# First version of a raw-semaphore kernel: RK4 FitzHugh-Nagumo scan in 16-step blocks, with the FP4 gated FFN and RMS norm of the previous block interleaved on the same engines

A Trainium2 kernel in raw Bass, reviewed for correctness before it was run.

## The reference

~~~python
import numpy as np
import jax
import jax.numpy as jnp
def _softmax(x, axis=-1):
    return jax.nn.softmax(x, axis=axis)
def _gelu(x):
    return jax.nn.gelu(x, approximate=True)
def _silu(x):
    return jax.nn.silu(x)
def _sigmoid(x):
    return jax.nn.sigmoid(x)
def _layernorm(x, axis=-1, eps=1e-05):
    m = jnp.mean(x, axis=axis, keepdims=True)
    v = jnp.var(x, axis=axis, keepdims=True)
    return (x - m) / jnp.sqrt(v + eps)
def _scatter_add(tgt, idx, src, axis=0):
    return tgt.at[idx].add(src)
def _segment_sum(src, seg, n):
    return jax.ops.segment_sum(src, seg, n)
kernel_name = 'mk_adaln_ffn_d1_seqx_r4_bbe53a'
def setup_inputs(seed: int=0):
    np.random.seed(seed)
    _w = jnp.asarray
    def _rec_inputs():
        import jax
        import jax.numpy as jnp
        _rk = jax.random.key(seed)
        x = 8.748e-05 + 1 * jax.random.normal(jax.random.fold_in(_rk, 1), (8, 256, 512), jnp.float32)
        _lenS = 256 - jax.random.randint(jax.random.fold_in(_rk, 7), (8,), 0, max(1, 256 // 4) + 1, jnp.int32)
        _lenS2 = 256 - jax.random.randint(jax.random.fold_in(_rk, 8), (8,), 0, max(1, 256 // 4) + 1, jnp.int32)
        cond_2048 = -9.80646e-05 + 1.00041 * jax.random.normal(jax.random.fold_in(_rk, 11), (8, 512), jnp.float32)
        return (x, cond_2048)
    x, cond_2048 = _rec_inputs()
    def _L0_cond_setup():
        import jax, jax.numpy as jnp
        import numpy as np
        DT = 0.01
        EPSILON = 0.08
        ALPHA = 0.7
        BETA = 0.8
        CLAMP = 20.0
        B, T, N = (64, 128, 512)
        def _derivative(q, p, drive, coupling, bias):
            i_couple = jnp.tanh(q) @ coupling.T
            dq = q - q ** 3 / 3.0 - p + drive + i_couple + bias
            dp = EPSILON * (q + ALPHA - BETA * p)
            return (dq, dp)
        def _rk4_step(q, p, drive, coupling, bias):
            dq1, dp1 = _derivative(q, p, drive, coupling, bias)
            dq2, dp2 = _derivative(q + 0.5 * DT * dq1, p + 0.5 * DT * dp1, drive, coupling, bias)
            dq3, dp3 = _derivative(q + 0.5 * DT * dq2, p + 0.5 * DT * dp2, drive, coupling, bias)
            dq4, dp4 = _derivative(q + DT * dq3, p + DT * dp3, drive, coupling, bias)
            q_next = q + DT / 6.0 * (dq1 + 2 * dq2 + 2 * dq3 + dq4)
            p_next = p + DT / 6.0 * (dp1 + 2 * dp2 + 2 * dp3 + dp4)
            q_next = jnp.clip(q_next, -CLAMP, CLAMP)
            p_next = jnp.clip(p_next, -CLAMP, CLAMP)
            return (q_next, p_next)
        key = jax.random.key(seed)
        k1, k2, k3, k4 = jax.random.split(key, 4)
        return {'q0': jax.random.normal(k1, (B, N), dtype=jnp.float32), 'p0': jax.random.normal(k2, (B, N), dtype=jnp.float32), 'input_drive_seq': jax.random.normal(k3, (B, T, N), dtype=jnp.float32), 'coupling': jax.random.normal(k4, (N, N), dtype=jnp.float32) * 0.01, 'bias': jnp.zeros((N,), dtype=jnp.float32)}
    _L0_cond_all = _L0_cond_setup()
    _L0_cond_in = {k: v for k, v in _L0_cond_all.items() if k in ('coupling', 'bias')}
    del _L0_cond_all
    def _L0_ffn_setup():
        import jax, jax.numpy as jnp
        import numpy as np
        _FP4_LUT = jnp.array([0.0, 0.5, 1.0, 1.5, 2.0, 3.0, 4.0, 6.0, -0.0, -0.5, -1.0, -1.5, -2.0, -3.0, -4.0, -6.0], dtype=jnp.float32)
        GROUP_SIZE = 128
        EPS = 1e-06
        def _dequant_fp4(packed_i32, scales_f16, group_size):
            out_f, in_p = packed_i32.shape
            w = packed_i32.astype(jnp.uint32)
            shifts = jnp.arange(8, dtype=jnp.uint32) * 4
            nib = w[:, :, None] >> shifts & jnp.uint32(15)
            vals = _FP4_LUT[nib.astype(jnp.int32)].reshape(out_f, in_p * 8)
            s = scales_f16.astype(jnp.float32).T
            s_full = jnp.repeat(s, group_size, axis=1)
            return vals * s_full
        key = jax.random.key(seed)
        k1, k2, k3, k4, k5 = jax.random.split(key, 5)
        B, S, H, I = (4, 512, 512, 1408)
        x = jax.random.normal(k1, (B, S, H), dtype=jnp.float32)
        gate_up_packed = jax.random.randint(k2, (2 * I, H // 8), 0, 2147483647, dtype=jnp.int32)
        gate_up_scales = jax.random.uniform(k3, (H // GROUP_SIZE, 2 * I), dtype=jnp.float32).astype(jnp.float16)
        down_packed = jax.random.randint(k4, (H, I // 8), 0, 2147483647, dtype=jnp.int32)
        down_scales = jax.random.uniform(k5, (I // GROUP_SIZE, H), dtype=jnp.float32).astype(jnp.float16)
        return {'x': x, 'gate_up_packed': gate_up_packed, 'gate_up_scales': gate_up_scales, 'down_packed': down_packed, 'down_scales': down_scales}
    _L0_ffn_all = _L0_ffn_setup()
    _L0_ffn_in = {k: v for k, v in _L0_ffn_all.items() if k in ('gate_up_packed', 'gate_up_scales', 'down_packed', 'down_scales')}
    del _L0_ffn_all
    return {'x': x, 'cond_2048': cond_2048, 'L0_cond_coupling': _L0_cond_in['coupling'], 'L0_cond_bias': _L0_cond_in['bias'], 'L0_ffn_gate_up_packed': _L0_ffn_in['gate_up_packed'], 'L0_ffn_gate_up_scales': _L0_ffn_in['gate_up_scales'], 'L0_ffn_down_packed': _L0_ffn_in['down_packed'], 'L0_ffn_down_scales': _L0_ffn_in['down_scales']}
def reference(x, cond_2048, L0_cond_coupling, L0_cond_bias, L0_ffn_gate_up_packed, L0_ffn_gate_up_scales, L0_ffn_down_packed, L0_ffn_down_scales):
    import jax
    import jax.numpy as jnp
    def _L0_cond_ref(q0, p0, input_drive_seq, coupling, bias):
        import jax, jax.numpy as jnp
        import numpy as np
        DT = 0.01
        EPSILON = 0.08
        ALPHA = 0.7
        BETA = 0.8
        CLAMP = 20.0
        B, T, N = (64, 128, 512)
        def _derivative(q, p, drive, coupling, bias):
            i_couple = jnp.tanh(q) @ coupling.T
            dq = q - q ** 3 / 3.0 - p + drive + i_couple + bias
            dp = EPSILON * (q + ALPHA - BETA * p)
            return (dq, dp)
        def _rk4_step(q, p, drive, coupling, bias):
            dq1, dp1 = _derivative(q, p, drive, coupling, bias)
            dq2, dp2 = _derivative(q + 0.5 * DT * dq1, p + 0.5 * DT * dp1, drive, coupling, bias)
            dq3, dp3 = _derivative(q + 0.5 * DT * dq2, p + 0.5 * DT * dp2, drive, coupling, bias)
            dq4, dp4 = _derivative(q + DT * dq3, p + DT * dp3, drive, coupling, bias)
            q_next = q + DT / 6.0 * (dq1 + 2 * dq2 + 2 * dq3 + dq4)
            p_next = p + DT / 6.0 * (dp1 + 2 * dp2 + 2 * dp3 + dp4)
            q_next = jnp.clip(q_next, -CLAMP, CLAMP)
            p_next = jnp.clip(p_next, -CLAMP, CLAMP)
            return (q_next, p_next)
        drive_tbn = jnp.swapaxes(input_drive_seq, 0, 1)
        def scan_fn(carry, drive):
            q, p = carry
            q, p = _rk4_step(q, p, drive, coupling, bias)
            return ((q, p), q)
        (_, _), q_trace_tbn = jax.lax.scan(scan_fn, (q0, p0), drive_tbn)
        return jnp.swapaxes(q_trace_tbn, 0, 1)
    def _L0_ffn_ref(x, gate_up_packed, gate_up_scales, down_packed, down_scales):
        import jax, jax.numpy as jnp
        import numpy as np
        _FP4_LUT = jnp.array([0.0, 0.5, 1.0, 1.5, 2.0, 3.0, 4.0, 6.0, -0.0, -0.5, -1.0, -1.5, -2.0, -3.0, -4.0, -6.0], dtype=jnp.float32)
        GROUP_SIZE = 128
        EPS = 1e-06
        def _dequant_fp4(packed_i32, scales_f16, group_size):
            out_f, in_p = packed_i32.shape
            w = packed_i32.astype(jnp.uint32)
            shifts = jnp.arange(8, dtype=jnp.uint32) * 4
            nib = w[:, :, None] >> shifts & jnp.uint32(15)
            vals = _FP4_LUT[nib.astype(jnp.int32)].reshape(out_f, in_p * 8)
            s = scales_f16.astype(jnp.float32).T
            s_full = jnp.repeat(s, group_size, axis=1)
            return vals * s_full
        I = gate_up_packed.shape[0] // 2
        w_gu = _dequant_fp4(gate_up_packed, gate_up_scales, GROUP_SIZE)
        w_down = _dequant_fp4(down_packed, down_scales, GROUP_SIZE)
        gate_up = jnp.einsum('bsh,oh->bso', x, w_gu)
        gate, up = (gate_up[..., :I], gate_up[..., I:])
        h = jax.nn.silu(gate) * up
        y = jnp.einsum('bsi,hi->bsh', h, w_down)
        rms = jnp.sqrt(jnp.mean(y * y, axis=-1, keepdims=True) + EPS)
        return y / rms
    x = x + _L0_ffn_ref(_L0_cond_ref(cond_2048, cond_2048, x, L0_cond_coupling, L0_cond_bias), L0_ffn_gate_up_packed, L0_ffn_gate_up_scales, L0_ffn_down_packed, L0_ffn_down_scales)
    return x
_drawn_inputs = setup_inputs
def setup_inputs(seed=0):
    import zlib
    import numpy as np
    out = dict(_drawn_inputs(seed))
    spreads = {'L0_cond_bias': (0.0, 0.1)}
    factors = {}
    for name, (base, spread) in spreads.items():
        noise = np.random.default_rng([zlib.crc32(name.encode()), seed]).standard_normal(out[name].shape)
        drawn = base * np.exp(spread * noise) if base else spread * noise
        out[name] = jnp.asarray(drawn.astype(out[name].dtype))
    for name, factor in factors.items():
        out[name] = (out[name] * factor).astype(out[name].dtype)
    return out
~~~

## The kernel

A first version; none has passed the check yet.

The kernel keeps the recurrent scan on the critical path and hides the FFN of the preceding 128 tokens in the gaps of its 64 RK4 stages. Each stage sums a split-fp16 tanh-coupling matmul with a cubic-plus-linear term prepared by VectorE and GpSimd. FP4 weights are unpacked once by bit moves into fp16 high and low parts held in SBUF. A static schedule spreads the FFN matmuls over the stages, semaphores are cleared after every block, and an epilogue handles the last 128 tokens.

~~~python
from contextlib import ExitStack
import numpy as np
import concourse.bass as bass
from concourse import mybir
F32 = mybir.dt.float32
F16 = mybir.dt.float16
I32 = mybir.dt.int32
ALU = mybir.AluOpType
ACT = mybir.ActivationFunctionType
AX = mybir.AxisListType
B, T, N = 8, 256, 512
I = 1408
P = 128
KT = N // P
CB = KT * B
STEPS = 16
BLOCKS = T // STEPS
STAGES = 4 * STEPS
TOK = STEPS * B
UNITS = I // P
UW = 2 * KT * P + N
DT, EPSILON, ALPHA, BETA, CLAMP = 0.01, 0.08, 0.7, 0.8, 20.0
S = 65536.0
CH = DT / 2
AH = CH * EPSILON
COEF = [CH, 2 * CH, CH / 3]
STAGE_COEF = [0, 0, 1, 2]
def linear_parts():
    r, p, q1, q2, q3, q4, one = np.eye(7)
    a, b = AH, BETA
    p2 = p + a * (q1 + ALPHA * one - b * p)
    p3 = p + a * (q2 + ALPHA * one - b * p2)
    p4 = p + 2 * a * (q3 + ALPHA * one - b * p3)
    p_next = (-p + p2 + 2 * p3 + p4 + a * (q4 + ALPHA * one - b * p4)) / 3
    return np.stack([q1 + CH * (r - p), q1 + CH * (r - p2), q1 + 2 * CH * (r - p3),
                     (-q1 + q2 + 2 * q3 + q4 + CH * (r - p4)) / 3, p_next])
LINEAR = linear_parts()
ROWS = len(LINEAR)
BY_R, BY_P, BY_Q1, BY_Q2, BY_Q3, BY_Q4, BY_ONE = range(7)
CUBE = [-COEF[STAGE_COEF[i]] / (3 * S * S) for i in range(4)]
SHIFT = [(COEF[STAGE_COEF[i]] + LINEAR[i, BY_Q1 + i]) / CUBE[i] for i in range(4)]
W_SCALE = 64.0
H_SCALE = 2.0 ** -9
Y_SCALE = W_SCALE * H_SCALE
FP4_BITS = 2.0 ** 14
EPS = 1e-6
FFN_FIRST, FFN_LAST = 4, 56
def ffn_schedule():
    order = []
    for u in range(UNITS + 1):
        if u < UNITS:
            order += [("gate_up", u, j, 1.0) for j in range(6 * KT)]
        if u >= 1:
            order += [("down", u - 1, j, N / P) for j in range(3)]
    total = sum(c for *_, c in order)
    at, done, spent = [[] for _ in range(STAGES)], {}, 0.0
    for kind, u, j, cost in order:
        s = FFN_FIRST + int(spent / total * (FFN_LAST + 1 - FFN_FIRST))
        if kind == "gate_up" and j == 6 * KT - 1:
            done[u] = s
        if kind == "down":
            s = max(s, done[u] + 5)
        at[s].append((kind, u, j))
        spent += cost
    return at, done
PE_AT, GATE_UP_AT = ffn_schedule()
LAST_DOWN = max(s for s in range(STAGES) if PE_AT[s])
def program(nc, x, drive, cond_t, coupling_t, bias_t, packed, scales, out):
    ctx = ExitStack()
    def sb(name, shape, dt=F32):
        return ctx.enter_context(nc.sbuf_tensor(name, shape, dt))
    def sem(name):
        return ctx.enter_context(nc.semaphore(name))
    with ctx:
        coup = sb("coup", [P, KT, N])
        wscan = sb("wscan", [P, 3, 2, KT, N], F16)
        hist = sb("hist", [P, KT, STEPS, B])
        q_raw = sb("q_raw", [P, KT, B])
        q_stage = [sb(f"q_stage{i}", [P, KT, B]) for i in (2, 3, 4)]
        p_state = sb("p_state", [P, KT, B])
        p_sum = sb("p_sum", [P, KT, B])
        th = sb("th", [P, KT, 2, B], F16)
        t32 = sb("t32", [P, KT, B])
        q_sq = sb("q_sq", [P, KT, B])
        q_cub = sb("q_cub", [P, KT, B])
        by = {n: sb(f"by_{n}", [P, ROWS, KT, B]) for n in ("drive", "p", "q1", "q2", "q3", "one")}
        term = sb("term", [P, ROWS, KT, B])
        sum_r = sb("sum_r", [P, ROWS, KT, B])
        sum_p = sb("sum_p", [P, ROWS, KT, B])
        sum_q1 = sb("sum_q1", [P, ROWS, KT, B])
        sum_q2 = sb("sum_q2", [P, ROWS, KT, B])
        sum_q3 = sb("sum_q3", [P, ROWS, KT, B])
        bias = sb("bias", [P, KT])
        bias_s = sb("bias_s", [P, KT, B])
        dr = sb("dr", [P, STEPS, KT, B])
        wffn = sb("wffn", [P, UNITS, 2, UW], F16)
        raw = [sb(f"raw{i}", [P, UW], I32) for i in range(2)]
        sc = [sb(f"sc{i}", [P, UW], F16) for i in range(2)]
        nib = sb("nib", [P, UW], I32)
        nib2 = sb("nib2", [P, UW], I32)
        w32 = sb("w32", [P, UW])
        shift = sb("shift", [P, 1], I32)
        xh = sb("xh", [P, KT, TOK], F16)
        xl = sb("xl", [P, KT, TOK], F16)
        silu = [sb(f"silu{i}", [P, TOK]) for i in range(2)]
        h32 = [sb(f"h32_{i}", [P, TOK]) for i in range(2)]
        hh = [sb(f"hh{i}", [P, TOK], F16) for i in range(2)]
        hl = [sb(f"hl{i}", [P, TOK], F16) for i in range(2)]
        junk = sb("junk", [P, N])
        sumsq = sb("sumsq", [P, 1])
        meansq = sb("meansq", [P, 1])
        rinv = sb("rinv", [P, 1])
        mhalf = sb("mhalf", [P, 1])
        xres = sb("xres", [P, N])
        osb = sb("osb", [P, N])
        HALF = 256
        scan_ps = ctx.enter_context(nc.psum_tensor("scan_ps", [P, 4 * HALF], F32))
        gu_ps = [ctx.enter_context(nc.psum_tensor(f"gu_ps{i}", [P, 512], F32)) for i in range(2)]
        y_ps = ctx.enter_context(nc.psum_tensor("y_ps", [P, N], F32))
        prod = scan_ps[:, 0:2 * HALF].rearrange("p (h r) -> p h r", h=2)
        local_ps = scan_ps[:, 2 * HALF:2 * HALF + CB].rearrange("p (c b) -> p c b", b=B)
        three = scan_ps[:, 0:3 * HALF].rearrange("p (k r) -> p r k", k=3)[:, 0:CB, :]
        three = three.rearrange("p (c b) k -> p c b k", b=B)
        stored = sem("stored")
        loaded = sem("loaded")
        raw_in = [sem(f"raw_in{i}") for i in range(2)]
        scan_in = sem("scan_in")
        names = ["q_ready", "tanh_hi", "tanh_32", "tanh_lo", "products", "squared", "cubed", "local_in",
                 "clipped", "pool_local", "pool_link", "dve_link", "p_ready", "r_read", "drive_hi", "drive_lo",
                 "xh_ready", "xl_ready", "gu_ready", "silu_ready", "h32_ready", "hh_ready", "hl_ready", "down_done",
                 "y_ready", "sumsq_ready", "rinv_ready", "out_ready", "xres_in", "osb_free", "dequant",
                 "dq_nib", "dq_w32", "dq_hi", "dq_lo"]
        sems = {n: sem(n) for n in names}
        first_num = min(s.num for s in sems.values())
        last_num = max(s.num for s in sems.values())
        assert last_num - first_num == len(names) - 1
        q_ready, tanh_hi, tanh_32, tanh_lo = (sems[n] for n in names[0:4])
        products, squared, cubed, local_in = (sems[n] for n in names[4:8])
        clipped, pool_local, pool_link, dve_link, p_ready, r_read, drive_hi, drive_lo = (
            sems[n] for n in names[8:16])
        xh_ready, xl_ready, gu_ready, silu_ready, h32_ready, hh_ready, hl_ready, down_done = (
            sems[n] for n in names[16:24])
        y_ready, sumsq_ready, rinv_ready, out_ready, xres_in, osb_free = (sems[n] for n in names[24:30])
        dq_nib, dq_w32, dq_hi, dq_lo = (sems[n] for n in names[31:35])
        def end_of_block():
            nc.gpsimd.sem_clear(range(first_num, last_num + 1))
            nc.all_engine_barrier()
        def gate_up(pe, u, j):
            half, r = divmod(j, 3 * KT)
            kt, which = divmod(r, 3)
            part, tokens = ((0, xh), (0, xl), (1, xh))[which]
            col = (half * KT + kt) * P
            if j == 0 and u >= 2:
                pe.wait_ge(h32_ready, u - 1)
            i = nc.tensor.matmul(gu_ps[u % 2][:, half * P:(half + 1) * P], wffn[:, u, part, col:col + P],
                                 tokens[:, kt, :], start=(r == 0), stop=(r == 3 * KT - 1))
            if j == 6 * KT - 1:
                i.then_inc(gu_ready, 1)
        def down(pe, u, j):
            if j == 0:
                pe.wait_ge(hl_ready, u + 1)
            part, h = ((0, hh), (0, hl), (1, hh))[j]
            i = nc.tensor.matmul(y_ps[:, :], h[u % 2][:, :], wffn[:, u, part, 2 * KT * P:UW],
                                 start=(u == 0 and j == 0), stop=(u == UNITS - 1 and j == 2))
            if j == 2:
                i.then_inc(down_done, 1)
        def ffn_silu(act, u):
            act.wait_ge(gu_ready, u + 1)
            if u >= 2:
                act.wait_ge(h32_ready, u - 1)
            nc.scalar.activation(silu[u % 2][:, :], gu_ps[u % 2][:, 0:P], ACT.Silu,
                                 scale=1.0 / W_SCALE).then_inc(silu_ready, 1)
        def ffn_h32(dve, u):
            dve.wait_ge(silu_ready, u + 1)
            if u >= 2:
                dve.wait_ge(hl_ready, u - 1)
            nc.vector.scalar_tensor_tensor(h32[u % 2][:, :], gu_ps[u % 2][:, P:2 * P], H_SCALE / W_SCALE,
                                           silu[u % 2][:, :], ALU.mult, ALU.mult).then_inc(h32_ready, 1)
        def ffn_hh(act, u):
            act.wait_ge(h32_ready, u + 1)
            if u >= 2:
                act.wait_ge(down_done, u - 1)
            nc.scalar.activation(hh[u % 2][:, :], h32[u % 2][:, :], ACT.Copy).then_inc(hh_ready, 1)
        def ffn_hl(dve, u):
            dve.wait_ge(hh_ready, u + 1)
            nc.vector.tensor_tensor(hl[u % 2][:, :], h32[u % 2][:, :], hh[u % 2][:, :],
                                    ALU.subtract).then_inc(hl_ready, 1)
        def hist_high(act, c):
            nc.scalar.activation(xh[:, c, :], hist[:, c].rearrange("p t b -> p (t b)"), ACT.Copy,
                                 scale=1.0 / S).then_inc(xh_ready, 1)
        def hist_low(dve, c):
            dve.wait_ge(xh_ready, c + 1)
            nc.vector.scalar_tensor_tensor(xl[:, c, :], hist[:, c].rearrange("p t b -> p (t b)"), 1.0 / S,
                                           xh[:, c, :], ALU.mult, ALU.subtract).then_inc(xl_ready, 1)
        def norm_sum(act):
            act.wait_ge(down_done, UNITS)
            nc.scalar.activation(junk[:, :], y_ps[:, :], ACT.Square,
                                 accum_out=sumsq[:, 0:1]).then_inc(sumsq_ready, 1)
        def norm_root(pool):
            pool.wait_ge(sumsq_ready, 1)
            nc.gpsimd.tensor_scalar(meansq[:, :], sumsq[:, :], 1.0 / N, EPS * Y_SCALE * Y_SCALE,
                                    ALU.mult, ALU.add).then_inc(rinv_ready, 1)
            pool.wait_ge(rinv_ready, 1)
            nc.gpsimd.tensor_tensor(rinv[:, :], meansq[:, :], mhalf[:, :], ALU.pow).then_inc(rinv_ready, 1)
        def norm_out(dve, n):
            if n == 0:
                dve.wait_ge(rinv_ready, 2)
                dve.wait_ge(xres_in, 16)
                dve.wait_ge(osb_free, 1)
            c = slice(n * P, (n + 1) * P)
            nc.vector.scalar_tensor_tensor(osb[:, c], y_ps[:, c], rinv[:, 0:1], xres[:, c],
                                           ALU.mult, ALU.add).then_inc(out_ready, 1)
        def sp_residual(sp, k):
            sp.wait_ge(stored, 16)
            sp.sem_inc(stored, -16)
            sp.sem_inc(osb_free, 1)
            sp.dma_start(xres[:, :], x_rows(x, k)).then_inc(xres_in, 16)
        def sp_store(sp, k):
            sp.wait_ge(out_ready, KT)
            sp.dma_start(x_rows(out, k), osb[:, :]).then_inc(stored, 16)
        def x_rows(ap, k):
            return ap.rearrange("b (k t) n -> k t b n", t=STEPS)[k]
        with nc.Block() as block:
            @block.sync
            def _(sp):
                sp.dma_start(coup[:, :, :], coupling_t).then_inc(scan_in, 16)
                sp.dma_start(q_raw[:, :, :], cond_t).then_inc(scan_in, 16)
                sp.dma_start(bias[:, :], bias_t).then_inc(scan_in, 16)
                sp.dma_start(dr[:, 0:8, :, :], drive[0]).then_inc(loaded, 16)
                for u in range(UNITS):
                    if u >= 2:
                        sp.wait_ge(dq_lo, u - 1)
                    words = packed[u].unsqueeze(1)
                    sp.dma_start(raw[u % 2][:, :], words.to_broadcast([P // 8, 8, UW])).then_inc(raw_in[u % 2], 16)
                    sp.dma_start(sc[u % 2][:, :], scales[u:u + 1, :].to_broadcast([P, UW])).then_inc(raw_in[u % 2], 16)
                sp.wait_ge(loaded, 16)
            @block.gpsimd
            def _(pool):
                nc.gpsimd.iota(shift[:, :], [[0, 1]], base=0, channel_multiplier=1).then_inc(pool_link, 1)
                for name, column, scale in (("drive", BY_R, S), ("p", BY_P, 1.0), ("q1", BY_Q1, 1.0),
                                            ("q2", BY_Q2, 1.0), ("q3", BY_Q3, 1.0)):
                    for row in range(ROWS):
                        nc.gpsimd.memset(by[name][:, row], float(LINEAR[row, column] * scale))
                nc.gpsimd.memset(mhalf[:, :], -0.5)
            @block.scalar
            def _(act):
                nc.scalar.preload_act_table(ACT.Silu)
                act.wait_ge(scan_in, 48)
                for n, coef in enumerate(COEF):
                    nc.scalar.activation(wscan[:, n, 0], coup[:, :, :], ACT.Copy,
                                         scale=coef * S).then_inc(tanh_hi, 1)
                for u in range(UNITS):
                    act.wait_ge(dq_w32, u + 1)
                    nc.scalar.activation(wffn[:, u, 0, :], w32[:, :], ACT.Copy).then_inc(dq_hi, 1)
            @block.vector
            def _(dve):
                count = [0]
                def link(ins):
                    count[0] += 1
                    ins.then_inc(dve_link, 1)
                    dve.wait_ge(dve_link, count[0])
                dve.wait_ge(scan_in, 48)
                nc.vector.tensor_scalar(p_state[:, :, :], q_raw[:, :, :], S, None, ALU.mult)
                nc.vector.tensor_scalar(hist[:, :, STEPS - 1, :], q_raw[:, :, :], S, None, ALU.mult)
                nc.vector.tensor_scalar(bias_s[:, :, :], bias[:, :].unsqueeze(2).to_broadcast([P, KT, B]), S, None,
                                        ALU.mult)
                dve.wait_ge(pool_link, 1)
                link(nc.vector.tensor_scalar(shift[:, :], shift[:, :], 7, 2, ALU.bitwise_and,
                                             ALU.logical_shift_left))
                link(nc.vector.tensor_copy(q_raw[:, :, :], hist[:, :, STEPS - 1, :]))
                for row in range(ROWS):
                    nc.vector.tensor_scalar(by["one"][:, row], bias_s[:, :, :], float(LINEAR[row, BY_R]),
                                            float(LINEAR[row, BY_ONE] * S), ALU.mult, ALU.add)
                for n, coef in enumerate(COEF):
                    dve.wait_ge(tanh_hi, n + 1)
                    nc.vector.scalar_tensor_tensor(wscan[:, n, 1], coup[:, :, :], coef * S, wscan[:, n, 0],
                                                   ALU.mult, ALU.subtract)
                for u in range(UNITS):
                    dve.wait_ge(raw_in[u % 2], 32 * (u // 2 + 1))
                    link(nc.vector.tensor_scalar(nib[:, :], raw[u % 2][:, :], shift[:, 0:1], 15,
                                                 ALU.logical_shift_right, ALU.bitwise_and))
                    link(nc.vector.scalar_tensor_tensor(nib2[:, :], nib[:, :], 3, nib[:, :],
                                                        ALU.logical_shift_left, ALU.bitwise_or))
                    link(nc.vector.tensor_scalar(nib[:, :], nib2[:, :], 0x47, 9, ALU.bitwise_and,
                                                 ALU.logical_shift_left))
                    fp4 = nib[:, :].bitcast(F16).rearrange("p (n two) -> p n two", two=2)[:, :, 0]
                    nc.vector.scalar_tensor_tensor(w32[:, :], fp4, FP4_BITS * W_SCALE, sc[u % 2][:, :],
                                                   ALU.mult, ALU.mult).then_inc(dq_w32, 1)
                    dve.wait_ge(dq_hi, u + 1)
                    nc.vector.tensor_tensor(wffn[:, u, 1, :], w32[:, :], wffn[:, u, 0, :],
                                            ALU.subtract).then_inc(dq_lo, 1)
                    dve.wait_ge(dq_lo, u + 1)
        end_of_block()
        def time_block(k, ffn):
            with nc.Block() as block:
                @block.sync
                def _(sp):
                    sp.dma_start(dr[:, 8:16, :, :], drive[2 * k + 1]).then_inc(drive_hi, 16)
                    if ffn:
                        sp_residual(sp, k - 1)
                    sp.wait_ge(r_read, 8)
                    sp.dma_start(dr[:, 0:8, :, :], drive[2 * k + 2]).then_inc(drive_lo, 16)
                    sp.wait_ge(drive_lo, 16)
                    if ffn:
                        sp_store(sp, k - 1)
                @block.tensor
                def _(pe):
                    for s in range(STAGES):
                        w = STAGE_COEF[s % 4]
                        pe.wait_ge(tanh_hi, s + 1)
                        for c in range(KT):
                            for kt in range(KT):
                                nc.tensor.matmul(prod[:, 0, c * B:(c + 1) * B],
                                                 wscan[:, w, 1, kt, c * P:(c + 1) * P], th[:, kt, 0, :],
                                                 start=(c == 0 and kt == 0), stop=False, skip_group_check=True)
                        pe.wait_ge(tanh_lo, s + 1)
                        for c in range(KT):
                            for kt in range(KT):
                                last = nc.tensor.matmul(prod[:, :, c * B:(c + 1) * B],
                                                        wscan[:, w, 0, kt, c * P:(c + 1) * P], th[:, kt, :, :],
                                                        start=False, stop=(c == KT - 1 and kt == KT - 1),
                                                        skip_group_check=True)
                        last.then_inc(products, 1)
                        if ffn:
                            for n, (kind, u, j) in enumerate(PE_AT[s]):
                                if kind == "gate_up" and u == 0 and j == 0:
                                    pe.wait_ge(xl_ready, KT)
                                (gate_up if kind == "gate_up" else down)(pe, u, j)
                @block.scalar
                def _(act):
                    for s in range(STAGES):
                        q = q_raw if s % 4 == 0 else q_stage[s % 4 - 1]
                        if s:
                            act.wait_ge(q_ready, s)
                        nc.scalar.activation(th[:, :, 0, :], q[:, :, :], ACT.Tanh,
                                             scale=1.0 / S).then_inc(tanh_hi, 1)
                        nc.scalar.activation(t32[:, :, :], q[:, :, :], ACT.Tanh, scale=1.0 / S).then_inc(tanh_32, 1)
                        if ffn:
                            if s < KT:
                                hist_high(act, s)
                            for u in range(UNITS):
                                if s == GATE_UP_AT[u] + 1:
                                    ffn_silu(act, u)
                                if s == GATE_UP_AT[u] + 3:
                                    ffn_hh(act, u)
                            if s == LAST_DOWN + 1:
                                norm_sum(act)
                @block.vector
                def _(dve):
                    linear = [sum_p[:, 0], sum_q1[:, 1], sum_q2[:, 2], sum_q3[:, 3]]
                    for s in range(STAGES):
                        t, i = divmod(s, 4)
                        before = hist[:, :, (t - 1) % STEPS, :]
                        q = before if i == 0 else q_stage[i - 1][:, :, :]
                        q_next = q_raw if i == 3 else q_stage[i]
                        if i == 0 and t:
                            dve.wait_ge(clipped, t)
                        elif s:
                            dve.wait_ge(q_ready, s)
                        nc.vector.tensor_tensor(q_sq[:, :, :], q, q, ALU.mult).then_inc(squared, 1)
                        dve.wait_ge(squared, s + 1)
                        nc.vector.scalar_tensor_tensor(q_cub[:, :, :], q_sq[:, :, :], SHIFT[i], q,
                                                       ALU.add, ALU.mult).then_inc(cubed, 1)
                        dve.wait_ge(tanh_32, s + 1)
                        nc.vector.tensor_tensor(th[:, :, 1, :], t32[:, :, :], th[:, :, 0, :],
                                                ALU.subtract).then_inc(tanh_lo, 1)
                        dve.wait_ge(cubed, s + 1)
                        dve.wait_ge(pool_local, s + 1)
                        nc.vector.scalar_tensor_tensor(local_ps, q_cub[:, :, :], CUBE[i], linear[i],
                                                       ALU.mult, ALU.add).then_inc(local_in, 1)
                        if i == 3:
                            nc.vector.scalar_tensor_tensor(p_sum[:, :, :], q, float(LINEAR[4, BY_Q4]),
                                                           sum_q3[:, 4], ALU.mult, ALU.add).then_inc(dve_link, 1)
                            dve.wait_ge(dve_link, t + 1)
                            nc.vector.tensor_scalar(p_state[:, :, :], p_sum[:, :, :], -CLAMP * S, CLAMP * S,
                                                    ALU.max, ALU.min).then_inc(p_ready, 1)
                        if ffn:
                            if s < KT:
                                hist_low(dve, s)
                            for u in range(UNITS):
                                if s == GATE_UP_AT[u] + 2:
                                    ffn_h32(dve, u)
                                if s == GATE_UP_AT[u] + 4:
                                    ffn_hl(dve, u)
                            if LAST_DOWN + 3 <= s < LAST_DOWN + 3 + KT:
                                norm_out(dve, s - LAST_DOWN - 3)
                        dve.wait_ge(local_in, s + 1)
                        dve.wait_ge(products, s + 1)
                        nc.vector.tensor_reduce(q_next[:, :, :], three, AX.X, ALU.add).then_inc(q_ready, 1)
                        if i == 3:
                            dve.wait_ge(q_ready, s + 1)
                            if ffn and t == 0:
                                dve.wait_ge(xl_ready, KT)
                            nc.vector.tensor_scalar(hist[:, :, t, :], q_raw[:, :, :], -CLAMP * S, CLAMP * S,
                                                    ALU.max, ALU.min).then_inc(clipped, 1)
                @block.gpsimd
                def _(pool):
                    count = [0]
                    def link(ins):
                        count[0] += 1
                        ins.then_inc(pool_link, 1)
                        pool.wait_ge(pool_link, count[0])
                    def add_times(to, x, name, base, first, signal=link):
                        rows = slice(first, ROWS)
                        wide = x.unsqueeze(1).to_broadcast([P, ROWS - first, KT, B])
                        link(nc.gpsimd.tensor_tensor(term[:, rows], wide, by[name][:, rows], ALU.mult))
                        signal(nc.gpsimd.tensor_tensor(to[:, rows], term[:, rows], base[:, rows], ALU.add))
                    def to_dve(ins):
                        ins.then_inc(pool_local, 1)
                        locals_done[0] += 1
                        pool.wait_ge(pool_local, locals_done[0])
                    locals_done = [0]
                    for t in range(STEPS):
                        if t == 8:
                            pool.wait_ge(drive_hi, 16)
                        wide = dr[:, t].unsqueeze(1).to_broadcast([P, ROWS, KT, B])
                        nc.gpsimd.tensor_tensor(term[:, :], wide, by["drive"][:, :], ALU.mult).then_inc(r_read, 1)
                        pool.wait_ge(r_read, t + 1)
                        link(nc.gpsimd.tensor_tensor(sum_r[:, :], term[:, :], by["one"][:, :], ALU.add))
                        if t:
                            pool.wait_ge(p_ready, t)
                        add_times(sum_p, p_state[:, :, :], "p", sum_r, 0, to_dve)
                        if t:
                            pool.wait_ge(clipped, t)
                        add_times(sum_q1, hist[:, :, (t - 1) % STEPS, :], "q1", sum_p, 1, to_dve)
                        pool.wait_ge(q_ready, 4 * t + 1)
                        add_times(sum_q2, q_stage[0][:, :, :], "q2", sum_q1, 2, to_dve)
                        pool.wait_ge(q_ready, 4 * t + 2)
                        add_times(sum_q3, q_stage[1][:, :, :], "q3", sum_q2, 3, to_dve)
                        if ffn and t == (LAST_DOWN + 1) // 4:
                            norm_root(pool)
            end_of_block()
        time_block(0, ffn=False)
        with nc.Block() as block:
            @block.sync
            def _(sp):
                sp.sem_inc(stored, 16)
        with nc.Fori(1, BLOCKS) as k:
            time_block(k, ffn=True)
        with nc.Block() as block:
            @block.sync
            def _(sp):
                sp_residual(sp, BLOCKS - 1)
                sp_store(sp, BLOCKS - 1)
                sp.wait_ge(stored, 16)
            @block.tensor
            def _(pe):
                pe.wait_ge(xl_ready, KT)
                for u in range(UNITS + 1):
                    if u < UNITS:
                        for j in range(6 * KT):
                            gate_up(pe, u, j)
                    if u >= 1:
                        for j in range(3):
                            down(pe, u - 1, j)
            @block.scalar
            def _(act):
                for c in range(KT):
                    hist_high(act, c)
                for u in range(UNITS):
                    ffn_silu(act, u)
                    ffn_hh(act, u)
                norm_sum(act)
            @block.vector
            def _(dve):
                for c in range(KT):
                    hist_low(dve, c)
                for u in range(UNITS):
                    ffn_h32(dve, u)
                    ffn_hl(dve, u)
                for n in range(KT):
                    norm_out(dve, n)
            @block.gpsimd
            def _(pool):
                norm_root(pool)
def kernel(x, cond_2048, L0_cond_coupling, L0_cond_bias, L0_ffn_gate_up_packed, L0_ffn_gate_up_scales,
           L0_ffn_down_packed, L0_ffn_down_scales):
    import concourse.bacc as bacc
    from concourse.bass_utils import run_bass_kernel_spmd
    x = np.asarray(x)
    halves = 2 * BLOCKS
    drive = x.reshape(B, halves, T // halves, KT, P).transpose(1, 4, 2, 3, 0)
    drive = np.concatenate([drive, drive[-1:]])
    gu = np.asarray(L0_ffn_gate_up_packed).reshape(2, UNITS, P, KT, P // 8).transpose(1, 4, 0, 3, 2)
    dn = np.asarray(L0_ffn_down_packed).reshape(N, UNITS, P // 8).transpose(1, 2, 0)
    packed = np.concatenate([gu.reshape(UNITS, P // 8, 2 * KT * P), dn], axis=2)
    gus = np.asarray(L0_ffn_gate_up_scales).reshape(KT, 2, UNITS, P).transpose(2, 1, 0, 3)
    scales = np.concatenate([gus.reshape(UNITS, 2 * KT * P), np.asarray(L0_ffn_down_scales)], axis=1)
    arrays = {
        "x": x,
        "drive": drive,
        "cond_t": np.asarray(cond_2048).reshape(B, KT, P).transpose(2, 1, 0),
        "coupling_t": np.asarray(L0_cond_coupling).reshape(N, KT, P).transpose(2, 1, 0),
        "bias_t": np.asarray(L0_cond_bias).reshape(KT, P).T,
        "packed": packed,
        "scales": scales,
    }
    arrays = {name: np.ascontiguousarray(a) for name, a in arrays.items()}
    nc = bacc.Bacc("TRN2", target_bir_lowering=False, num_devices=1)
    args = [nc.dram_tensor(name, a.shape, mybir.dt.from_np(a.dtype), kind="ExternalInput").ap()
            for name, a in arrays.items()]
    out = nc.dram_tensor("out", (B, T, N), F32, kind="ExternalOutput").ap()
    program(nc, *args, out)
    r = run_bass_kernel_spmd(nc, [arrays], core_ids=[0])
    return r.results[0]["out"]
~~~

## The check

The check is the build for the chip, then a run in the instruction-level simulator with its race detector on. The run must end, and the outputs must be finite and agree with the reference within bounds. The ways it can end:

A. it passes
B. a data race: two accesses to the same memory (SBUF, PSUM or DRAM) that nothing orders, a PSUM bank conflict among them
C. a semaphore race: a wait that different increments can meet, or an increment or clear that is not ordered with a wait and can change what the wait sees
D. deadlock or hang: instructions wait on each other for ever, whether the build finds the cycle, the simulator stops, or the run times out
E. NaN or inf turns up in an output or on the way
F. wrong values: finite, but they differ from the reference by more than the check allows
G. a read of memory that was never written or still holds another tile's data, or an access out of bounds
H. the build refuses the kernel: no space, an operand or instruction that the hardware rules do not allow, or a check of the builder such as low-precision accumulation
I. the chip stops the program with an error

## The review, before the run

**Algebra and layouts.**
- `linear_parts` reproduces RK4. `(-q1 + q2 + 2 * q3 + q4)/3 + CH/3*k4` equals the reference update.
- `SHIFT` folds in the missing linear term of the current stage's q.
- Tanh of the unclipped `q_raw` is harmless, since tanh is saturated at 20.
- In the FP4 decode, `& 0x47 << 9` puts the sign at bit 15 and e1, e0, m at bits 11 to 9. All eight magnitudes, subnormal 0.5 included, need the factor 2^14.
- The packed, scale and drive transposes match the column offsets. `drive[32]` exists through the padding.

**Space.** SBUF comes to about 165 KiB per partition. PSUM uses five banks.

**PSUM bits.** One `start` clears bank 0 per stage. Later columns and the second half then overwrite first and add afterwards, as the Trainium skill's page "PSUM — Partial Sum Buffer" describes. In `gu_ps`, half 0 is complete before the start of half 1.

**Bank sharing.**
- `scan_ps` is safe: PE waits for `tanh_hi`, and ACT waits for `q_ready` before producing it.
- `gu_ps` is safe: `h32_ready` holds back PE, and `silu_ready` orders ACT before DVE.
- `y_ps` is safe through `down_done`, `rinv_ready` and the barrier.

**SBUF reuse.**
- `th`, `t32` and `q_stage` are ordered by `q_ready` and `pool_local`.
- `sum_*` and `p_state` are ordered by `p_ready` and `pool_local`.
- `hist` is protected by `xl_ready` at t = 0.
- `hh` and `hl` are ordered by `down_done`, directly or through `hh_ready`.
- `raw` and `sc` reload only after `dq_lo >= u-1`.
- The lower half of `dr` reloads after `r_read >= 8`.
- `osb` is guarded by `stored` and then `osb_free`.

**Semaphore clears.** `drive_hi`, `drive_lo` and `xres_in` are each waited for inside their block. This relies on the Block exit joining the engines before `sem_clear`.

**The FFN schedule against 64 stages.** This deserves the least trust, because the tail positions derive from `LAST_DOWN` and nothing checks that they fit.
- The total cost is 11·24 + 11·3·4 = 396, spread over 56 + 1 − 4 = 53 stages.
- The last gate_up matmul of unit 10 has `spent` = 24 + 9·36 + 23 = 371. Its stage is 4 + int(371/396·53) = 4 + 49 = 53, so `done[10]` is 53.
- The last down group starts at `spent` = 384, whose natural stage is 55. The line `s = max(s, done[u] + 5)` moves it to 58, past `FFN_LAST` = 56.
- All three matmuls of that group land on 58, so `LAST_DOWN` is 58.

The tail of a block with `ffn=True` then runs as follows.
- `norm_sum` runs on ACT at s = 59, which is inside the range.
- `norm_root` runs on Pool at t = 59 // 4 = 14, after that step's `pool_local` reaches 60. DVE can therefore pass stage 59 and no cycle forms.
- `if LAST_DOWN + 3 <= s < LAST_DOWN + 3 + KT` selects s = 61, 62, 63 and 64. The loop is `for s in range(STAGES)` with `STAGES` = 64, so s stops at 63.
- `norm_out` is emitted for n = 0, 1 and 2 only. The n = 3 slice is never emitted.

Each `norm_out` adds one to `out_ready`, so it reaches 3. `sp_store` executes `sp.wait_ge(out_ready, KT)`, which needs 4. SP never issues the store and never reaches the end of the block. The other engines finish and stop at the join.

Nothing else increments `out_ready`. The epilogue emits all four slices but is never reached. `time_block(0, ffn=False)` has no such wait, so the stop comes on the first loop trip, k = 1.

**What could fail earlier.** The build could object to a [128, N] tile paired with a [16, 8, N] DRAM view, to `sem_inc(stored, -16)`, or to `pow` in a GpSimd `tensor_tensor`. No rule shown forbids any of them. No unordered access was found in setup or block 0.

A 0.01, B 0.03, C 0.02, D 0.85, E 0.01, F 0.01, G 0.01, H 0.05, I 0.01

Forecast: D

## The result

The version deadlocked.

~~~text
DeadlockException: Deadlock detected!
simulate(): machine quiescent with 5 timeline(s) still parked — deadlock:
  core 0 I-4021: parked on SemWait { wait: SyncWait { sync_type: semaphore, id: 132, ant_name: Some("out_ready"), wait_mode: sem_ge_imm, wait_value: Some(4), wait_reg: None }, receive_overhead_ns: 0 }
  core 0 I-8091: parked on SemWait { wait: SyncWait { sync_type: semaphore, id: 97, ant_name: Some("barrier_Pool_Activation_PE_DVE_SP_release"), wait_mode: sem_ge_imm, wait_value: Some(1), wait_reg: None }, receive_overhead_ns: 4 }
  core 0 I-8093: parked on SemWait { wait: SyncWait { sync_type: semaphore, id: 97, ant_name: Some("barrier_Pool_Activation_PE_DVE_SP_release"), wait_mode: sem_ge_imm, wait_value: Some(1), wait_reg: None }, receive_overhead_ns: 12 }
  core 0 I-8095: parked on SemWait { wait: SyncWait { sync_type: semaphore, id: 97, ant_name: Some("barrier_Pool_Activation_PE_DVE_SP_release"), wait_mode: sem_ge_imm, wait_value: Some(1), wait_reg: None }, receive_overhead_ns: 11 }
  core 0 I-8099: parked on SemWait { wait: SyncWait { sync_type: semaphore, id: 96, ant_name: Some("barrier_Pool_Activation_PE_DVE_SP_gather"), wait_mode: sem_ge_imm, wait_value: Some(4), wait_reg: None }, receive_overhead_ns: 8 }
  Core 0: DVE waits for PL, PL waits for SP, SP waits for DVE.
  The program has branches, so an instruction said to be still to come may never run.
  Core 0: DVE is stuck at I-8095 (EventSemaphore, just after kernel.py:394): barrier_Pool_Activation_PE_DVE_SP_release (Sem97) is 0 and must be >= 1. PL I-8100 (EventSemaphore, just before kernel.py:146) would add 4, but comes 1 instruction after I-8099, where PL is stuck; 2 more instructions would add to it.
  Core 0: PL is stuck at I-8099 (EventSemaphore, just before kernel.py:146): barrier_Pool_Activation_PE_DVE_SP_gather (Sem96) is 3 and must be >= 4. SP I-8096 (Drain, just after kernel.py:220) would add 1, but comes 2 instructions after I-4021, where SP is stuck; 11 more instructions would add to it.
  Core 0: SP is stuck at I-4021 (DMACopy, kernel.py:220): out_ready (Sem132) is 3 and must be >= 4. DVE I-7661 (TensorScalarPtr, kernel.py:211) adds 1 on each pass of its loop, and DVE is stuck in that loop at I-8095; 6 more instructions would add to it.
  Core 0: PE is stuck at I-8093 (EventSemaphore, just after kernel.py:319): barrier_Pool_Activation_PE_DVE_SP_release (Sem97) is 0 and must be >= 1. PL I-8100 (EventSemaphore, just before kernel.py:146) would add 4, but comes 1 instruction after I-8099, where PL is stuck; 2 more instructions would add to it.
  ... the rest is left out
~~~

## The repair

A later version passed the same check. Against the failing version:

~~~diff
--- before.py
+++ after.py
@@ -44,7 +44,7 @@
 Y_SCALE = W_SCALE * H_SCALE
 FP4_BITS = 2.0 ** 14
 EPS = 1e-6
-FFN_FIRST, FFN_LAST = 4, 56
+FFN_FIRST, FFN_LAST = 4, 54
 def ffn_schedule():
     order = []
     for u in range(UNITS + 1):
~~~

## Why

**The fault.** The block's FFN tail is placed relative to `LAST_DOWN`, and for this schedule it does not fit in the 64 stages. Three lines are involved:

- `FFN_FIRST, FFN_LAST = 4, 56` sets where the work is spread.
- `s = max(s, done[u] + 5)` can push a down group past `FFN_LAST`.
- `if LAST_DOWN + 3 <= s < LAST_DOWN + 3 + KT:` sits inside `for s in range(STAGES):` and drops any stage of 64 or later without a message.

**The arithmetic.** The total cost is 11·24 + 11·3·4 = 396, spread over 56 + 1 − 4 = 53 stages.

- The last gate_up matmul of unit 10 starts at `spent` = 24 + 9·36 + 23 = 371. Its stage is 4 + int(371·53/396) = 4 + 49 = 53, so `done[10]` = 53.
- The first down matmul of unit 10 starts at `spent` = 384, whose natural stage is 55. The `max` moves it to 58, and its two companions land there too, so `LAST_DOWN` = 58.
- `norm_out` is therefore due at s = 61, 62, 63 and 64. The loop ends at 63, so the program contains three of the four.

**The message.** In SP's code `sp_store` is the last call of the block, and its first line is `sp.wait_ge(out_ready, KT)`, with `KT` = 4. In VectorE's code the three `norm_out` calls come in the last three stages, and after stage 63 only the block's exit join remains.

VectorE finishes its stages and parks on the barrier release, as PE does. GpSimd gathers arrivals and holds 3 of 4, because SP has not arrived. SP holds `out_ready` at 3 and needs 4. The only source of a fourth increment is beyond the join that SP itself keeps closed.

This is the printed cycle: DVE waits for PL, PL waits for SP, SP waits for DVE. The tool counts one increment at kernel.py:211 plus "6 more instructions would add to it". That is seven, matching three in the loop body and four in the unreached epilogue.

The message does not print the trip. `time_block(0, ffn=False)` never makes this wait, and no trip with `ffn=True` can finish, so it must be k = 1.

**The repair.** The one changed line is `FFN_FIRST, FFN_LAST = 4, 54`. The spread is now 51 stages.

- `done[10]` = 4 + int(371·51/396) = 4 + 47 = 51.
- The last down group has natural stage 53 and is moved to 56, so `LAST_DOWN` = 56.
- `norm_out` falls at s = 59, 60, 61 and 62. All four are emitted, `out_ready` reaches 4, and SP issues the store.

The steps before the tail still line up. `norm_sum` is at s = 57. `norm_root` is at t = 57 // 4 = 14, behind GpSimd's wait for `q_ready` of 58 and before stage 60's inputs. VectorE can therefore reach s = 59 and find `rinv_ready` coming.

This cures the fault, since the missing work is now done, and the repaired version passed the same check. Lowering the wait to 3 would only have removed the hang: the last 128 columns of `osb` would still not have been computed (not run).

**What remains.** Nothing in the repair checks that the tail fits, so other shapes or costs could drop calls again. By the same arithmetic 55 would also fit, with `LAST_DOWN` = 57 and `norm_out` at 60 to 63 (not run). The failing run stopped at the first FFN block, so by itself it says nothing of the values. The passing run covers those for the repaired schedule.

## On a chip

The chip would hang too: the instruction that adds the fourth increment is not in the block's program, so SP's wait can never be met and the store is never issued. The code shows the missing increment, and the Trainium skill's page "Debugging Trainium Hangs" lists unsatisfiable semaphore waits among the usual causes of kernel hangs, and says that an execute that outlives its timeout returns `NRT_TIMEOUT` or status 1204. No chip run is shown.

## The review in hindsight

The review was right in both letter and cause. The deciding step was to compute the schedule with numbers instead of trusting `FFN_LAST`: `done[10]` = 53, `LAST_DOWN` = 58, then `norm_out` at "s = 61, 62, 63 and 64" against a loop that stops at 63. It then set the three increments against `sp.wait_ge(out_ready, KT)` and predicted that SP would be the engine stuck and that the others would stop at the join, which is what the tool printed.

It also separated block 0, which has no such wait, from the first loop trip. The early build objections it weighed did not materialise. One figure is loose but without effect: the SBUF tiles add up to about 158 KiB per partition before any padding, not 165.

## What to carry to other kernels

When a static schedule places follow-on work at offsets from a computed last slot, evaluate that slot with real numbers and check that every offset lies inside the loop's range. A clamp such as a minimum distance can push the slot past the constant that seems to bound it. A Python `if` that matches a loop index can drop work silently, so count the calls actually emitted against the value that the consumer waits for. An assertion in the schedule builder that the last offset is below the stage count would expose this before any run (not run here).
